# A change to a kernel

A Trainium2 kernel in raw Bass. Each change is traced through the code before it is run; then its result is given, and at the end why.

## The inputs

From the reference program:

~~~python
kernel_name = 'mk_adaln_d2_jaxref_r8_7abfa1'
~~~

The reference program's inputs, by name, type and shape:

~~~text
L0_attn_x: float32 [1, 1024, 256]
L0_attn_Wq: float32 [256, 256]
L0_attn_bq: float32 [256]
L0_attn_Wk: float32 [256, 256]
L0_attn_bk: float32 [256]
L0_attn_Wv: float32 [256, 256]
L0_attn_bv: float32 [256]
L0_attn_Wg: float32 [256, 256]
L0_attn_bg: float32 [256]
L0_attn_Wo: float32 [256, 256]
L0_attn_bo: float32 [256]
L0_ffn_gate_W_packed: int32 [2048, 128]
L0_ffn_gate_scales: float32 [2048, 8]
L0_ffn_up_W_packed: int32 [2048, 128]
L0_ffn_up_scales: float32 [2048, 8]
L0_ffn_down_W_packed: int32 [256, 1024]
L0_ffn_down_scales: float32 [256, 64]
L0_c: float32 [1, 256]
L0_wmod: float32 [256, 1536]
L1_attn_Wq: float32 [256, 256]
L1_attn_bq: float32 [256]
L1_attn_Wk: float32 [256, 256]
L1_attn_bk: float32 [256]
L1_attn_Wv: float32 [256, 256]
L1_attn_bv: float32 [256]
L1_attn_Wo: float32 [256, 256]
L1_attn_bo: float32 [256]
L1_ffn_ln1_w: float32 [256]
L1_ffn_ln2_w: float32 [256]
L1_ffn_Wq: float32 [256, 256]
L1_ffn_Wk: float32 [256, 256]
L1_ffn_Wv: float32 [256, 256]
L1_ffn_Wo: float32 [256, 256]
L1_ffn_A: float32 [256, 16]
L1_ffn_B: float32 [16, 1024]
L1_ffn_W_in_base: float32 [1024, 256]
L1_ffn_W_up_base: float32 [1024, 256]
L1_ffn_W_down: float32 [256, 1024]
L1_c: float32 [1, 256]
L1_wmod: float32 [256, 1536]
~~~

## The kernel

This version passes the check below. Parts that the changes do not touch are left out, as marked.

~~~python
from contextlib import ExitStack
import numpy as np
import concourse.bass as bass
from concourse import mybir
ALU = mybir.AluOpType
ACT = mybir.ActivationFunctionType
AX = mybir.AxisListType.X
F32 = mybir.dt.float32
F32R = mybir.dt.float32r
BF16 = mybir.dt.bfloat16
I32 = mybir.dt.int32
U16 = mybir.dt.uint16
P = 128
T = 1024
D = 256
H = 16
DH = D // H
NT = T // P
KC = D // P
HALF = 512
NH = T // HALF
CHUNK = 64
F0, F1 = 2048, 1024
FC = (F0 // P, F1 // P)
FC_BASE = (0, F0 // P)
R = 16
VW = P + 8
PARTS_ROWS = 96
NEG = -1.0e30
BLOCKS = [(0, 0), (0, 1), (1, 0), (1, 1), (2, 0), (2, 1), (3, 1), (3, 0)]
GROUPS = H // 4
def p1_banks():
    banks = []
    for blk, (g, c) in enumerate(BLOCKS):
        for ch in range(c + 1):
            for qt in range(4 * c, 4 * c + 4):
                w = min(HALF, (qt + 1) * P - ch * HALF)
                k = HALF // w
                for h0 in range(0, 4, k):
                    banks.append((blk, g, c, qt, ch, w, h0, k))
    return banks
BANKS = p1_banks()
BANKS_END = [max(i for i, x in enumerate(BANKS) if x[0] == blk) + 1 for blk in range(len(BLOCKS))]
STEPS = [(blk, g, c, kt) for blk, (g, c) in enumerate(BLOCKS) for kt in range(4 * c + 4)]
STEPS_END = [max(i for i, x in enumerate(STEPS) if x[0] == blk) + 1 for blk in range(len(BLOCKS))]
FULL = [blk for blk, (g, c) in enumerate(BLOCKS) if c == 1]
SPARE = len(STEPS) - 12
def p2_cols(c, kt):
    q0 = max(kt * P, c * HALF)
    return q0, (c + 1) * HALF - q0
def is_diag(c, kt):
    return kt // 4 == c
WT_BANK = (6, 7, 6, 7, 6, 6, 7, 0, 1, 6, 7, 0)
KV_BANK = (2, 3, 6)
RING = 3
def attention_order():
# ... lines 57 to 62 left out
    loaded = [None] * len(BLOCKS)
# ... lines 64 to 67 left out
    def in_ring(what, i, cost):
        nonlocal used, pe
        b = used % RING
        pe = max(pe, freed[b]) + cost
        order.append((what, i, b, holder[b]))
        holder[b] = (what, i)
        used += 1
        return b
    def ready_score():
        if scores == 2 * len(STEPS):
            return None
        i, half = divmod(scores, 2)
        blk = STEPS[i][0]
        if loaded[blk] is None:
            return None
        t = max(pair_free[half], loaded[blk])
        if i >= 2:
            if values < i - 1:
                return None
            t = max(t, value_end[i - 2])
        return t
    def ready_value():
        if values == len(STEPS) or (values, 1) not in ex:
            return None
        blk, _, c, kt = STEPS[values]
        return max(ex[(values, 1)] + hop, copied if kt == 0 else 0.0)
    while values < len(STEPS) or maxima or outs:
        choice = []
        ring = freed[used % RING]
        if maxima:
            choice.append((max(maxima[0][0], ring), 0, "rowmax"))
        if outs:
            choice.append((max(outs[0][0], ring), 1, "out"))
        if banks < len(BANKS):
            choice.append((ring, 2, "max"))
        t = ready_value()
        if t is not None:
            choice.append((t, 3, "value"))
        t = ready_score()
        if t is not None:
            choice.append((t, 4, "score"))
        now = [x for x in choice if x[0] <= pe]
        t, _, what = min(now, key=lambda x: x[1]) if now else min(choice)
        pe = max(pe, t)
        if what == "max":
            blk, g, c, qt, ch, w, h0, k = BANKS[banks]
            b = in_ring("max", banks, k * (w / 2.4 + 14 + 58 * (ch == qt // 4)))
            dve = max(dve, pe + hop) + 157 + 1.04 * k * w
            freed[b] = dve + hop
            banks += 1
            if banks == BANKS_END[blk]:
                if c == 1:
                    dve += 250
                maxima.append((dve + 1700, blk))
        elif what == "rowmax":
            blk = maxima.pop(0)[1]
            b = in_ring("rowmax", blk, 80)
            act = max(act, pe + hop) + 255
            freed[b] = act + hop
            loaded[blk] = act + 3300
        elif what == "out":
            blk = outs.pop(0)[1]
# ... lines 130 to 155 left out
ORDER = attention_order()
def build(nc, a, out):
    ctx = ExitStack()
    with ctx:
        def sb(name, shape, dt=F32):
            return ctx.enter_context(nc.sbuf_tensor(name, shape, dt))
        def sem(name):
            return ctx.enter_context(nc.semaphore(name))
        def overlay(*groups):
            made, most, size = [], 0, {F32: 4, F32R: 4, I32: 4, BF16: 2, U16: 2}
            for group in groups:
                with ExitStack() as e:
                    made.append([e.enter_context(nc.sbuf_tensor(*x)) for x in group])
                most = max(most, sum(int(np.prod(x[1][1:])) * size[x[2]] for x in group))
            sb("hold_" + groups[0][0][0], [P, most // 4], F32)
            return made
# ... lines 172 to 203 left out
        part_sets = [[parts[:, 0], parts[:, 1], other[:, 0], other[:, 1]] for other in (parts2, parts3)]
# ... lines 205 to 247 left out
        psum = ctx.enter_context(nc.psum_tensor("psum", [P, 8, HALF], F32))
        bank = [psum[:, i, :] for i in range(8)]
        scr = nc.dram_tensor("parts_scratch", [4, P, 3, T], BF16, kind="Internal").ap()
        names = """ld_x ld_vec ld_wmod0 ld_wmod0b ld_raw0 ld_bias ld_rope ld_packed ld_scales ld_wmod1
            ld_raw1 ld_raw2 ld_a ld_b
            idz ident_ok const_ok vp_ones kr_ones a_rep_ok b_zero
            silu_c mod_mm mod_cp mod_1 mod_2 mod_ok vec_t vec_ok s4 nib_ok
            wt_t wt_hi wt_lo
            ln_stats ln_mv ln_ve ln_sd ln_rs ln_xn ln_t ln_f ln_hi ln_hl
            pj vj qk_b v_b g_b rp_t1 rp_t2 rp_add el_ex el_f sg
            q_t q_e kv kmd cu oc cd cr ca att_w
            att_t at_e wo_m ysem bt x_upd
            qt sp_h sp_r sp_m sp_l pw qr_ld0 qr_ld1 qr_ld2 qr_ld3 vp_e
            p1_s p1_mx m_max m_step m_t m_c m_ld0 m_ld1 s2 ex pv ob ot at_r
            u_t ss_ok ss_ve ss_sd ss_rs dg rb_m rb_ok a_f a_hi_s woa_m woa_ok ab
            z_m z_ok ha_m mm_f mm_h mm_ok bst h_f h_hi_s h_ok fs
            dq w_sc wf_t wf_h wf_l g_m u_m gl_s it_s it_h it_l fdn out_done""".split()
        names += [f"nat{i}" for i in range(FC[1])]
        S = {n: sem(n) for n in names}
        block = ctx.enter_context(nc.Block())
        @block.sync
        def _(sp):
            def load(dst, src, s):
                sp.dma_start(dst, src).then_inc(S[s], 16)
            xin = a["L0_attn_x"].rearrange("o (t p) d -> p (o t) d", p=P)
            load(x[:, 0:4, :], xin[:, 0:4, :], "ld_x")
# ... lines 274 to 304 left out
            load(a_nat[:, :, :], a["L1_ffn_A"].rearrange("(o p) r -> p o r", p=P), "ld_a")
            sp.wait_ge(S["b_zero"], 1)
            for i in range(3):
                load(b_raw[32 * i:32 * i + R, :], a["L1_ffn_B"], "ld_b")
            sp.wait_ge(S["mod_mm"], 2)
            load(wmod1[:, :, :], a["L1_wmod"].rearrange("(c p) n -> p c n", p=P), "ld_wmod1")
            sp.wait_ge(S["wt_t"], 9)
            for i, n in enumerate("qkvo"):
                load(raw[:, i], a[f"L1_ffn_W{n}"].rearrange("(o p) k -> p o k", p=P), "ld_raw2")
            def parts_out(l, dt):
                for is_k in range(2):
                    w2 = 2 * dt + is_k
                    sp.wait_ge(S["sp_l"], 2 * (4 * l + w2 + 1))
                    sp.dma_start(scr[w2], part_sets[l][w2][:, :, :]).then_inc(S["pw"], 16)
            def spread(l, gp):
                dt, four = divmod(gp, 2)
                if four == 0:
                    sp.wait_ge(S["pw"], 16 * (4 * l + 2 * dt + 2))
                for is_k, (dst, order) in enumerate([(qr, (0, 1, 0, 1, 0, 2)), (kr, (1, 1, 2, 2, 0, 1))]):
                    for slot, part in enumerate(order):
                        sp.dma_start(dst[DH * slot:DH * (slot + 1), 4 * gp:4 * gp + 4, :],
                                     scr[2 * dt + is_k, 4 * DH * four:4 * DH * (four + 1), part, :].rearrange(
                                         "(h d) t -> d h t", d=DH)).then_inc(S[f"qr_ld{gp}"], 16)
            def row_max(l, blk):
                n = len(BLOCKS) * l + blk
                g, c = BLOCKS[blk]
                sp.wait_ge(S["m_c"], n + 1)
                for j in range(4):
                    sp.dma_start(qr[PARTS_ROWS:PARTS_ROWS + 3, 4 * g + j, c * HALF:(c + 1) * HALF],
                                 m3T[12 * j:12 * j + 12, n % 2, :]).then_inc(S[f"m_ld{n % 2}"], 16)
            for l in range(2):
                parts_out(l, 0)
                spread(l, 0)
                spread(l, 1)
                parts_out(l, 1)
                row_max(l, 0)
                spread(l, 2)
                row_max(l, 1)
                spread(l, 3)
                for blk in range(2, len(BLOCKS)):
                    row_max(l, blk)
            sp.wait_ge(S["s2"], 2 * 2 * len(STEPS))
            sp.wait_ge(S["p1_s"], 2 * len(BANKS))
            for f in range(FC[1]):
                for m, n in enumerate(["W_in_base", "W_up_base"]):
                    load(nat[:, m * F0 + f * D:m * F0 + (f + 1) * D],
# ... lines 351 to 354 left out
            for v in range(4):
                sp.wait_ge(S["x_upd"], 12 + v + 1)
                sp.dma_start(xout[:, 2 * v:2 * v + 2, :], x[:, 2 * v:2 * v + 2, :]).then_inc(S["out_done"], 16)
            sp.wait_ge(S["out_done"], 64)
        @block.tensor
        def _(pe):
            def mm3(dst, st_hi, st_lo, mv_hi, mv_lo, first, last):
                pe.matmul(dst, st_hi, mv_hi, start=first, stop=False)
                pe.matmul(dst, st_hi, mv_lo, start=False, stop=False)
                return pe.matmul(dst, st_lo, mv_hi, start=False, stop=last)
            def weight(i, src, split_before=0):
                b = bank[WT_BANK[i]]
                if split_before:
                    pe.wait_ge(S["wt_lo"], split_before)
                for kc in range(KC):
                    for o in range(KC):
                        m = pe.transpose(b[:, kc * D + o * P:kc * D + (o + 1) * P],
                                         src[:, o, kc * P:(kc + 1) * P], ident[:, :])
                m.then_inc(S["wt_t"], 1)
            def layer_norm(n):
                for u in range(4):
                    half, dt = divmod(u, 2)
                    pe.wait_ge(S["ln_xn"], 8 * n + 4 * half + 4)
                    if n == 1 and u == 3:
                        pe.wait_ge(S["mod_cp"], 4)
                    for j in range(4):
                        m = pe.transpose(bank[u][:, j * P:(j + 1) * P],
                                         xn[:, 4 * half + j, dt * P:(dt + 1) * P], ident[:, :])
                    m.then_inc(S["ln_t"], 1)
            def token_major(t, dst, c0, c1):
                for kc in range(KC):
                    m = mm3(dst, h_hi[:, kc, t * P:(t + 1) * P], h_lo[:, kc, t * P:(t + 1) * P],
                            w_hi[:, kc, c0:c1], w_lo[:, kc, c0:c1], kc == 0, kc == KC - 1)
                return m
            def attention_transposes(k):
                for u in range(4):
                    half, dt = divmod(u, 2)
                    pe.wait_ge(S["att_w"], 8 * k + (4 * half + 4 if k == 0 else 8))
                    for j in range(4):
                        m = pe.transpose(bank[(6, 7, 0, 1)[u]][:, j * P:(j + 1) * P],
                                         att[:, 4 * half + j, dt * P:(dt + 1) * P], ident[:, :])
                    m.then_inc(S["att_t"], 1)
            def out_projection(k):
                for u in range(4):
                    half, dt = divmod(u, 2)
                    pe.wait_ge(S["at_e"], 4 * k + 2 * half + 2)
                    for kc in range(KC):
                        m = pe.matmul(bank[2 + u][:, :], woT[k][:, kc, dt * P:(dt + 1) * P],
                                      attT[k][:, kc, half * HALF:(half + 1) * HALF],
                                      start=kc == 0, stop=kc == KC - 1)
                    m.then_inc(S["wo_m"], 1)
            def update(r):
                for v in range(4):
                    pe.wait_ge(S["ysem"], 4 * r + 2 * (v // 2) + 2)
                    if v >= 2:
                        pe.wait_ge(S["x_upd"], 4 * r + v - 1)
                    for j in range(2):
                        for dt in range(KC):
                            m = pe.transpose(bank[6 + v % 2][:, j * D + dt * P:j * D + (dt + 1) * P],
                                             y[:, dt, (2 * v + j) * P:(2 * v + j + 1) * P], ident[:, :])
                    m.then_inc(S["bt"], 1)
# ... lines 416 to 433 left out
            def mlp_in(f, n):
                i, half = divmod(n, 2)
                N = 2 * FC_BASE[f] + n
# ... lines 437 to 459 left out
            def mlp_down(f, n):
                i, half = divmod(n, 2)
                N = 2 * FC_BASE[f] + n
                b = i % 2
                pe.wait_ge(S["it_l"], N + 1)
                for dt in range(KC):
                    w = slice(4 * P + dt * P, 4 * P + (dt + 1) * P)
                    m = mm3(bank[2 * half + dt][:, :], wf_hi[:, b, w], wf_lo[:, b, w],
                            it_hi[:, N % 2, :], it_lo[:, N % 2, :], i == 0, i == FC[f] - 1)
                m.then_inc(S["fdn"], 1)
            def mlp(f):
                units = 2 * FC[f]
                for n in range(units + 1):
                    if n < units:
                        mlp_in(f, n)
                    if n >= 1:
                        mlp_down(f, n - 1)
                    if n % 2 == 0 and n // 2 + 1 < FC[f]:
                        mlp_weights(f, n // 2 + 1)
# ... lines 479 to 481 left out
            def modulation(wmod, l, b, j):
                for kc in range(KC):
                    m = pe.matmul(bank[b][:, j:j + 1], wmod[:, kc, j * P:(j + 1) * P], silc[:, l, kc:kc + 1],
                                  start=kc == 0, stop=kc == KC - 1)
                return m
# ... lines 487 to 511 left out
            def q_transpose(t):
                pe.wait_ge(S["el_f"], t + 1)
                if t >= 2:
                    pe.wait_ge(S["q_e"], t - 1)
                elif t == 0:
                    pe.wait_ge(S["ln_f"], 4)
                for dt in range(KC):
                    m = pe.transpose(bank[t % 2][:, dt * P:(dt + 1) * P], qk[:, t, dt * P:(dt + 1) * P], ident[:, :])
                m.then_inc(S["q_t"], 1)
            def kv_chunk(c):
                t, r = divmod(c, 2)
                rows = slice(CHUNK * r, CHUNK * (r + 1))
                pe.wait_ge(S["el_f"], t + 1)
                if c == 3:
                    pe.wait_ge(S["cu"], 1)
                elif c > 3:
                    pe.wait_ge(S["kmd"], c - 3)
                for f in range(2):
                    m = pe.matmul(bank[KV_BANK[c % 3]][:, f * VW:(f + 1) * VW],
                                  qk[rows, t, D + f * P:D + (f + 1) * P], v1[rows, t, f, :], start=True, stop=True)
                m.then_inc(S["kv"], 1)
            def out_chunk(c):
                t, r = divmod(c, 2)
                rows = slice(CHUNK * r, CHUNK * (r + 1))
                pe.wait_ge(S["cu"], c + 1)
                pe.wait_ge(S["q_e"], t + 1)
                if r == 0 and t >= 2:
                    pe.wait_ge(S["ca"], t - 1)
                for f in range(2):
                    m = pe.matmul(bank[4 + t % 2][rows, f * VW:(f + 1) * VW],
                                  qT[:, f, c * CHUNK:(c + 1) * CHUNK], cum[:, c % 4, f, :], start=True, stop=True)
                m.then_inc(S["oc"], 1)
# ... lines 544 to 590 left out
            for t in range(NT):
                pe.wait_ge(S["ln_hl"], 8 + 2 * (t // 4) + 2)
                if t >= 2:
                    pe.wait_ge(S["qk_b"], 8 + t - 1)
                    pe.wait_ge(S["vp_e"], t - 1)
                token_major(t, bank[4 + 2 * (t % 2)][:, :], 0, 512).then_inc(S["pj"], 1)
                token_major(t, bank[5 + 2 * (t % 2)][:, 0:D], 512, 768).then_inc(S["vj"], 1)
            pe.wait_ge(S["ln_f"], 12)
            for w in range(8):
                dt, is_k, half = w // 4, (w // 2) % 2, w % 2
                pe.wait_ge(S["rp_add"], 8 + 4 * half + 4)
                if w >= 4:
                    pe.wait_ge(S["sp_r"], w - 3)
                for j in range(4):
                    c0 = is_k * D + dt * P
                    m = pe.transpose(bank[w % 4][:, j * P:(j + 1) * P], qk[:, 4 * half + j, c0:c0 + P], ident[:, :])
                m.then_inc(S["qt"], 1)
            def attention(l):
                pe.wait_ge(S["sp_r"], 8 * l + 8)
                pe.wait_ge(S["vp_e"], 8 * l + 8)
                pe.wait_ge(S["kr_ones"], 1)
                pe.wait_ge(S["const_ok"], 1)
                def bank_free(before):
                    if before is None:
                        return
                    what, i = before
                    if what == "max":
                        pe.wait_ge(S["p1_mx"], len(BANKS) * l + i + 1)
                    elif what == "rowmax":
                        pe.wait_ge(S["m_c"], len(BLOCKS) * l + i + 1)
                    else:
                        pe.wait_ge(S["att_w"], 8 * (l + 1) + i + 1)
                groups = []
                for what, i, *at in ORDER:
                    if what == "max":
                        blk, g, c, qt, ch, w, h0, k = BANKS[i]
                        if g not in groups:
                            groups.append(g)
                            pe.wait_ge(S[f"qr_ld{g}"], 16 * 12 * (l + 1))
                        bank_free(at[1])
                        diag = ch == qt // 4
                        for j in range(k):
                            h = 4 * g + h0 + j
                            b = bank[at[0]][:, j * w:(j + 1) * w]
                            m = pe.matmul(b, qr[0:PARTS_ROWS, h, qt * P:(qt + 1) * P],
                                          kr[0:PARTS_ROWS, h, ch * HALF:ch * HALF + w], start=True, stop=not diag)
                            if diag:
                                m = pe.matmul(b[:, w - P:w], identb[:, :], tri[:, :], start=False, stop=True)
                        m.then_inc(S["p1_s"], 1)
                    elif what == "rowmax":
                        n = len(BLOCKS) * l + i
                        pe.wait_ge(S["m_step"], 4 * n + 4)
                        bank_free(at[1])
                        pe.transpose(bank[at[0]][:, :].bitcast(BF16)[0:48, 0:P],
                                     m3[:, n % 2, :, :, :].rearrange("p a b c -> p (a b c)"), identb[:, :]
                                     ).then_inc(S["m_t"], 1)
                    elif what == "score":
                        blk, gp, c, kt = STEPS[i]
                        n = 2 * (len(STEPS) * l + i) + at[0]
                        q0, w = p2_cols(c, kt)
# ... lines 651 to 675 left out
                    elif what == "out":
# ... lines 677 to 681 left out
                        m.then_inc(S["ot"], 1)
                pe.wait_ge(S["p1_mx"], len(BANKS) * (l + 1))
            attention(0)
            attention_transposes(1)
# ... lines 686 to 710 left out
                m.then_inc(S["u_t"], 1)
            for half in range(2):
                pe.wait_ge(S["dg"], 4 * half + 4)
                pe.matmul(bank[4 + half][:, :], ones[:, :], t1[:, half, :], start=True, stop=True
                          ).then_inc(S["rb_m"], 1)
            for w in range(8):
                dt, is_k, half = w // 4, (w // 2) % 2, w % 2
                pe.wait_ge(S["ln_hl"], 12 + 2 * half + 2)
                if w >= 4:
                    pe.wait_ge(S["sp_r"], 8 + w - 3)
                tok = slice(half * HALF, (half + 1) * HALF)
                for kc in range(KC):
                    c0 = is_k * D + dt * P
                    m = mm3(bank[w % 4][:, :], w_hi[:, kc, c0:c0 + P], w_lo[:, kc, c0:c0 + P],
                            h_hi[:, kc, tok], h_lo[:, kc, tok], kc == 0, kc == KC - 1)
                m.then_inc(S["qt"], 1)
            pe.wait_ge(S["rb_ok"], 2)
            for t in range(NT):
                if t >= 2:
                    pe.wait_ge(S["vp_e"], 8 + t - 1)
                token_major(t, bank[5 + 2 * (t % 2)][:, 0:D], 512, 768).then_inc(S["vj"], 1)
            attention(1)
# ... lines 733 to 754 left out
        def _(act):
            def weight_hi(i, dst, off):
                act.wait_ge(S["wt_t"], i + 1)
                act.copy(dst[:, :, off:off + D], bank[WT_BANK[i]][:, :].rearrange("p (c k) -> p c k", c=KC)
                         ).then_inc(S["wt_hi"], 1)
            def layer_norm_std(n):
                act.wait_ge(S["ln_ve"], n + 1)
                act.activation(sd[:, :], ve[:, :], ACT.Sqrt).then_inc(S["ln_sd"], 1)
            def layer_norm_mod(n):
                l, second = divmod(n, 2)
                act.wait_ge(S["mod_ok"], (1, 2, 3, 3)[n])
                for u in range(4):
                    half, dt = divmod(u, 2)
                    act.wait_ge(S["ln_t"], 4 * n + u + 1)
                    act.activation(hT[:, dt, half * HALF:(half + 1) * HALF], bank[u][:, :], ACT.Identity,
                                   scale=onep[:, l, 6 * second + 2 + dt:6 * second + 3 + dt],
                                   bias=mod[:, l, 6 * second + dt:6 * second + dt + 1]).then_inc(S["ln_f"], 1)
            def attention_out(k):
                for u in range(4):
                    half, dt = divmod(u, 2)
                    act.wait_ge(S["att_t"], 4 * k + u + 1)
                    b, dst = bank[(6, 7, 0, 1)[u]], attT[k][:, dt, half * HALF:(half + 1) * HALF]
                    if k == 1:
                        q = act.activation(dst, b[:, :], ACT.Identity, bias=vec[:, 3, dt:dt + 1])
                    else:
                        q = act.copy(dst, b[:, :])
                    q.then_inc(S["at_e"], 1)
            def projected(k):
                act.wait_ge(S["mod_ok"], k + 2)
                for u in range(4):
                    half, dt = divmod(u, 2)
                    act.wait_ge(S["wo_m"], 4 * k + u + 1)
                    act.activation(y[:, dt, half * HALF:(half + 1) * HALF], bank[2 + u][:, :], ACT.Identity,
                                   scale=gate[:, k, 4 + dt:5 + dt], bias=gbo[:, k, dt:dt + 1]).then_inc(S["ysem"], 1)
            def v_copy(l):
                for t in range(NT):
                    act.wait_ge(S["vj"], 8 * (l + 1) + t + 1)
                    if l == 0 and t == 0:
                        act.wait_ge(S["vp_ones"], 1)
                    act.copy(vp[:, t, :, 0:DH], bank[5 + 2 * (t % 2)][:, 0:D].rearrange("p (h d) -> p h d", h=H)
                             ).then_inc(S["vp_e"], 1)
            def split(l):
                def middle(w):
                    act.wait_ge(S["sp_r"], 8 * l + w + 1)
                    n, half = divmod(w, 2)
                    act.copy(part_sets[l][n][:, (1, 2)[n % 2], half * HALF:(half + 1) * HALF], rest[:, w % 2, :]
                             ).then_inc(S["sp_m"], 1)
                for w in range(9):
                    if w < 8:
                        n, half = divmod(w, 2)
                        act.wait_ge(S["qt"], 8 * l + w + 1)
                        if l == 1:
                            act.wait_ge(S["pw"], 16 * (n + 1))
                        act.copy(part_sets[l][n][:, (0, 1)[n % 2], half * HALF:(half + 1) * HALF], bank[w % 4][:, :]
                                 ).then_inc(S["sp_h"], 1)
                    if w >= 1:
                        middle(w - 1)
            def mlp_operand_hi(u):
                half, dt = divmod(u, 2)
                act.wait_ge(S["h_f"], u + 1)
                act.copy(h_hi[:, dt, half * HALF:(half + 1) * HALF], t2[:, u % 2, :]).then_inc(S["h_hi_s"], 1)
            def attention(l):
                for what, i, *at in ORDER:
                    if what == "score":
                        blk, gp, c, kt = STEPS[i]
                        n = 2 * (len(STEPS) * l + i) + at[0]
                        w = p2_cols(c, kt)[1]
                        if i == 0 and at[0] == 0:
                            act.wait_ge(S["pw"], 16 * (4 * l + 4))
                        act.wait_ge(S["s2"], n + 1)
                        if n >= 4:
                            act.wait_ge(S["pv"], n - 3)
                        b = 4 + 2 * at[0]
                        act.activation(pt[:, n % 4, :, 0:w], psum[:, b:b + 2, 0:w], ACT.Exp, scale=0.25
                                       ).then_inc(S["ex"], 1)
                        if l == 1 and at[0] == 1 and i - SPARE in (1, 3, 5, 7):
                            mlp_operand_hi((i - SPARE) // 2)
                    elif what == "rowmax":
                        n = len(BLOCKS) * l + i
                        act.wait_ge(S["m_t"], n + 1)
                        if n >= 2:
# ... lines 836 to 838 left out
                    elif what == "copy":
                        n = 8 * l + i
                        act.wait_ge(S["pv"], 2 * (len(STEPS) * l + STEPS_END[i]))
                        if n >= 2:
                            act.wait_ge(S["ot"], n - 1)
                        act.copy(osb[:, n % 2, :], bank[3][:, :]).then_inc(S["ob"], 1)
            def mlp_weights_hi(f, i):
                n = FC_BASE[f] + i
                if n >= 2:
                    act.wait_ge(S["fdn"], 2 * (n - 1))
                for k, (b, c0, c1) in enumerate([(6, 0, 512), (7, 512, 768)]):
                    act.wait_ge(S["wf_t"], 2 * n + k + 1)
                    act.copy(wf_hi[:, i % 2, c0:c1], bank[b][:, 0:c1 - c0]).then_inc(S["wf_h"], 1)
            def mlp(f, func):
                units = 2 * FC[f]
                for n in range(units + 1):
                    N = 2 * FC_BASE[f] + n
# ... lines 856 to 943 left out
        def _(ve_):
            dve = ve_
            def weight_lo(i, n, off):
                dve.wait_ge(S["wt_hi"], i + 1)
                dve.tensor_tensor(w_lo[:, :, off:off + D], bank[WT_BANK[i]][:, :].rearrange("p (c k) -> p c k", c=KC),
                                  w_hi[:, :, off:off + D].bitcast(F32), ALU.subtract).then_inc(S["wt_lo"], 1)
            def layer_norm_stats(n, t0):
                for t in range(t0, t0 + 2):
                    if n == 0:
                        dve.wait_ge(S["ld_x"], 32)
                    else:
                        dve.wait_ge(S["x_upd"], 4 * (n - 1) + t // 2 + 1)
                    dve.bn_stats(stats[:, t, :], x[:, t, :]).then_inc(S["ln_stats"], 1)
                for t in range(max(t0 - 2, 0), NT if t0 == NT - 2 else t0):
                    dve.wait_ge(S["ln_stats"], 8 * n + t + 1)
                    dve.bn_aggr(mv[:, t, :], stats[:, t, :]).then_inc(S["ln_mv"], 1)
            def layer_norm(n):
                dve.wait_ge(S["ln_mv"], 8 * n + 8)
                dve.tensor_scalar(ve[:, :], mv[:, :, 1], 1e-5, None, ALU.add).then_inc(S["ln_ve"], 1)
                dve.wait_ge(S["ln_sd"], n + 1)
                dve.reciprocal(rs[:, :], sd[:, :]).then_inc(S["ln_rs"], 1)
                dve.wait_ge(S["ln_rs"], n + 1)
                for t in range(NT):
                    dve.tensor_scalar(xn[:, t, :], x[:, t, :], mv[:, t, 0:1], rs[:, t:t + 1],
                                      ALU.subtract, ALU.mult).then_inc(S["ln_xn"], 1)
            def halves(n):
                for u in range(5):
                    if u < 4:
                        half, dt = divmod(u, 2)
                        dve.wait_ge(S["ln_f"], 4 * n + u + 1)
                        tok = slice(half * HALF, (half + 1) * HALF)
                        dve.tensor_copy(h_hi[:, dt, tok], hT[:, dt, tok]).then_inc(S["ln_hi"], 1)
                    if u >= 1:
                        half, dt = divmod(u - 1, 2)
# ... lines 978 to 981 left out
            def modulation_copy(i, l, b, c0, c1):
                dve.wait_ge(S["mod_mm"], i + 1)
                dve.tensor_copy(mod[:, l, c0:c1], bank[b][:, c0:c1]).then_inc(S["mod_cp"], 1)
            def modulation_first():
                modulation_copy(0, 0, 5, 0, 4)
                dve.wait_ge(S["mod_cp"], 1)
                dve.tensor_scalar(onep[:, 0, 0:4], mod[:, 0, 0:4], 1.0, None, ALU.add).then_inc(S["mod_ok"], 1)
# ... lines 989 to 1005 left out
            def pairs(ap, l, i):
                if l == 0:
                    return ap.rearrange("p (h j two) -> p h j two", h=2 * H, two=2)[:, :, :, i]
                return ap.rearrange("p (h two j) -> p h two j", h=2 * H, two=2)[:, :, i, :]
            def rope_cos(l, t):
                dve.wait_ge(S["qk_b"], 8 * l + t + 1)
                if t >= 2:
                    dve.wait_ge(S["el_f" if l == 0 else "rp_add"], t - 1 if l == 0 else 8 + t - 1)
                dve.tensor_tensor(t1[:, t % 2, :].rearrange("p (h d) -> p h d", d=DH),
                                  qk[:, t, :].rearrange("p (h d) -> p h d", d=DH),
                                  rope_c[:, l, t, :].unsqueeze(1).to_broadcast([P, 2 * H, DH]), ALU.mult
                                  ).then_inc(S["rp_t1"], 1)
            def rope_add(l, t):
                dve.wait_ge(S["rp_t1"], 8 * l + t + 1)
                dve.wait_ge(S["rp_t2"], 8 * l + t + 1)
                dve.scalar_tensor_tensor(qk[:, t, :], t1[:, t % 2, :], 1.0 - l, t2[:, t % 2, :], ALU.add, ALU.add
                                         ).then_inc(S["rp_add"], 1)
            def update(r):
                dve.wait_ge(S["ln_xn"], 8 * (r + 1))
                for v in range(4):
                    dve.wait_ge(S["bt"], 4 * r + v + 1)
                    dve.tensor_tensor(x[:, 2 * v:2 * v + 2, :], bank[6 + v % 2][:, :].rearrange("p (t d) -> p t d", t=2),
                                      x[:, 2 * v:2 * v + 2, :], ALU.add).then_inc(S["x_upd"], 1)
                    if r < 3 and v >= 1:
                        layer_norm_stats(r + 1, 2 * v - 2)
                if r < 3:
                    layer_norm_stats(r + 1, 6)
            def split(l):
                for w in range(9):
                    if w < 8:
                        n, half = divmod(w, 2)
                        dve.wait_ge(S["sp_h"], 8 * l + w + 1)
                        if w >= 2:
                            dve.wait_ge(S["sp_l"], 8 * l + w - 1)
                        dve.tensor_tensor(rest[:, w % 2, :], bank[w % 4][:, :],
                                          part_sets[l][n][:, (0, 1)[n % 2], half * HALF:(half + 1) * HALF], ALU.subtract
                                          ).then_inc(S["sp_r"], 1)
                    if w >= 1:
                        n, half = divmod(w - 1, 2)
                        tok = slice(half * HALF, (half + 1) * HALF)
                        dve.wait_ge(S["sp_m"], 8 * l + w)
                        dve.tensor_tensor(part_sets[l][n][:, (2, 0)[n % 2], tok], rest[:, (w - 1) % 2, :],
                                          part_sets[l][n][:, (1, 2)[n % 2], tok], ALU.subtract).then_inc(S["sp_l"], 1)
            def scaled_product(u, w, f_sem, ok_sem, ok_base):
                half, dt = divmod(u, 2)
                tok = slice(half * HALF, (half + 1) * HALF)
                dve.wait_ge(S["rb_ok"], half + 1)
                if u >= 2:
                    dve.wait_ge(S[ok_sem], ok_base + u - 1)
                dve.scalar_tensor_tensor(t2[:, u % 2, :], hT[:, dt, tok], vec[:, w, dt:dt + 1], rb[:, tok],
                                         ALU.mult, ALU.mult).then_inc(S[f_sem], 1)
            def scaled_low(u, hi_sem, ok_sem):
                half, dt = divmod(u, 2)
                tok = slice(half * HALF, (half + 1) * HALF)
                dve.wait_ge(S[hi_sem], u + 1)
                dve.tensor_tensor(h_lo[:, dt, tok], t2[:, u % 2, :], h_hi[:, dt, tok].bitcast(F32),
                                  ALU.subtract).then_inc(S[ok_sem], 1)
            def low_rank_halves():
                dve.wait_ge(S["a_rep_ok"], 2)
                dve.tensor_copy(a_hi[:, :, :], a_rep[:, :, :]).then_inc(S["ab"], 1)
                dve.wait_ge(S["ab"], 1)
                dve.tensor_tensor(a_lo[:, :, :], a_rep[:, :, :], a_hi[:, :, :].bitcast(F32), ALU.subtract
                                  ).then_inc(S["ab"], 1)
                dve.wait_ge(S["ld_b"], 48)
                dve.wait_ge(S["pw"], 16 * 8)
                dve.tensor_copy(b_hi[0:96, :], b_raw[0:96, :]).then_inc(S["bst"], 1)
                dve.wait_ge(S["bst"], 1)
                dve.tensor_tensor(b_hi[32:64, :], b_raw[32:64, :], b_hi[32:64, :].bitcast(F32), ALU.subtract
                                  ).then_inc(S["bst"], 1)
            def mlp_operands(k):
                if k == 0:
                    dve.wait_ge(S["vj"], 24)
                    low_rank_halves()
                elif k <= 8 and k % 2 == 1:
                    scaled_product(k // 2, 6, "h_f", "h_ok", 0)
                elif k <= 8:
                    scaled_low(k // 2 - 1, "h_hi_s", "h_ok")
            def attention(l):
                for what, i, *at in ORDER:
                    if what == "max":
                        n = len(BANKS) * l + i
                        blk, g, c, qt, ch, w, h0, k = BANKS[i]
                        nb = len(BLOCKS) * l + blk
                        dve.wait_ge(S["p1_s"], n + 1)
                        if i == (BANKS_END[blk - 1] if blk else 0) and nb >= 2:
# ... lines 1091 to 1100 left out
                    elif what == "out":
# ... lines 1102 to 1106 left out
                        b = bank[at[0]][:, :].rearrange("p (t h d) -> p t h d", t=4, h=4)
                        dve.reciprocal(rd[:, :, :], b[:, :, :, DH]).then_inc(S["at_r"], 1)
                        dve.wait_ge(S["at_r"], n + 1)
                        dve.tensor_tensor(att[:, 4 * c:4 * c + 4, 4 * gp * DH:4 * (gp + 1) * DH].rearrange(
                            "p t (h d) -> p t h d", h=4), b[:, :, :, 0:DH],
                            rd[:, :, :].unsqueeze(3).to_broadcast([P, 4, 4, DH]), ALU.mult).then_inc(S["att_w"], 1)
            def dequantise_bits(i):
                g2 = packed[:, 0:2 * F0].bitcast(U16).rearrange("p (m f k two) -> p m f k two", m=2, f=FC[0], two=2)
# ... lines 1115 to 1128 left out
            def dequantise_value(i):
                dve.wait_ge(S["dq"], 5 * i + 2)
                dve.tensor_scalar(nib[:, :, :], nib[:, :, :], 0x3E00, None, ALU.bitwise_or).then_inc(S["dq"], 1)
                dve.wait_ge(S["dq"], 5 * i + 3)
                dve.tensor_scalar(dbl[:, :, :], nib[:, :, :].bitcast(BF16), 2.0, -0.25, ALU.mult, ALU.add
                                  ).then_inc(S["dq"], 1)
                dve.wait_ge(S["dq"], 5 * i + 4)
                dve.tensor_tensor(dbl[:, :, :], dbl[:, :, :], nib[:, :, :].bitcast(BF16), ALU.min
                                  ).then_inc(S["dq"], 1)
                dve.wait_ge(S["dq"], 5 * i + 5)
                dve.tensor_tensor(nib[:, :, :], dbl[:, :, :].bitcast(U16), sgn[:, :, :], ALU.bitwise_or
                                  ).then_inc(S["nib_ok"], 1)
            def mlp_weights_lo(f, i):
                n = FC_BASE[f] + i
                if n >= 2:
                    dve.wait_ge(S["fdn"], 2 * (n - 1))
                for k, (b, c0, c1) in enumerate([(6, 0, 512), (7, 512, 768)]):
                    dve.wait_ge(S["wf_h"], 2 * n + k + 1)
                    dve.tensor_tensor(wf_lo[:, i % 2, c0:c1], bank[b][:, 0:c1 - c0],
                                      wf_hi[:, i % 2, c0:c1].bitcast(F32), ALU.subtract).then_inc(S["wf_l"], 1)
            def mlp(f):
                units = 2 * FC[f]
                for n in range(units):
                    N = 2 * FC_BASE[f] + n
# ... lines 1153 to 1172 left out
            def elu_add(t):
                dve.wait_ge(S["el_ex"], t + 1)
                dve.scalar_tensor_tensor(qk[:, t, :], t1[:, t % 2, :], 1.0, qk[:, t, :], ALU.min, ALU.max
                                         ).then_inc(S["el_f"], 1)
# ... lines 1177 to 1192 left out
            def denominators(t):
                dve.wait_ge(S["oc"], 2 * t + 2)
                if t:
                    dve.wait_ge(S["cr"], t)
                b = bank[4 + t % 2][:, 0:2 * VW].rearrange("p (f e) -> p f e", f=2)
                dve.tensor_scalar(rc[:, 0, :, :], b[:, :, P:VW], 1e-6, None, ALU.add).then_inc(S["cd"], 1)
            def reciprocals(t):
                dve.wait_ge(S["cd"], t + 1)
                if t:
                    dve.wait_ge(S["ca"], t)
                dve.reciprocal(rc[:, 1, :, :], rc[:, 0, :, :]).then_inc(S["cr"], 1)
            def normalise(t):
                dve.wait_ge(S["cr"], t + 1)
                b = bank[4 + t % 2][:, 0:2 * VW].rearrange("p (f e) -> p f e", f=2)
                dve.tensor_tensor(att[:, t, :].rearrange("p (f h d) -> p f h d", f=2, h=8),
                                  b[:, :, 0:P].rearrange("p f (h d) -> p f h d", h=8),
                                  rc[:, 1, :, :].unsqueeze(3).to_broadcast([P, 2, 8, DH]), ALU.mult
                                  ).then_inc(S["ca"], 1)
# ... lines 1211 to 1289 left out
            for half in range(2):
# ... lines 1291 to 1295 left out
                tok = slice(half * HALF, (half + 1) * HALF)
                dve.tensor_copy(m_hi[0:96, tok], t2[0:96, half, :]).then_inc(S["mm_h"], 1)
                dve.wait_ge(S["mm_h"], half + 1)
                dve.tensor_tensor(m_hi[64:96, tok], t2[64:96, half, :], m_hi[64:96, tok].bitcast(F32), ALU.subtract
                                  ).then_inc(S["mm_ok"], 1)
            mlp(1)
            for u in range(4):
                half, dt = divmod(u, 2)
                dve.wait_ge(S["fdn"], 2 * (FC[0] + FC[1]) - 1 + half)
                tok = slice(half * HALF, (half + 1) * HALF)
                dve.tensor_tensor(hT[:, dt, tok], bank[u][:, :], hT[:, dt, tok], ALU.add).then_inc(S["fs"], 1)
            update(3)
        @block.gpsimd
        def _(pool):
# ... lines 1310 to 1319 left out
            pool.affine_select(out=blocks, in_=blocks, compare_op=ALU.is_ge, fill=0.0, base=0,
                               pattern=[[-DH, 8], [0, DH]], channel_multiplier=1).then_inc(S["idz"], 1)
            pool.affine_select(out=bd[:, P:VW], in_=bd[:, P:VW], compare_op=ALU.is_ge, fill=0.0, base=0,
                               pattern=[[-DH, 8]], channel_multiplier=1).then_inc(S["idz"], 1)
            pool.affine_select(out=tri[:, :], in_=tri[:, :], compare_op=ALU.is_ge, fill=NEG, base=0,
                               pattern=[[-1, P]], channel_multiplier=1).then_inc(S["idz"], 1)
# ... lines 1326 to 1328 left out
            pool.affine_select(out=bd[:, P:VW], in_=bd[:, P:VW], compare_op=ALU.is_ge, fill=0.0, base=DH - 1,
                               pattern=[[DH, 8]], channel_multiplier=-1).then_inc(S["const_ok"], 1)
            pool.memset(b_raw[0:96, :], 0.0).then_inc(S["b_zero"], 1)
            pool.memset(a_rep[:, :, :], 0.0).then_inc(S["a_rep_ok"], 1)
# ... lines 1333 to 1358 left out
            def mlp(f):
                def scale(i):
                    pool.wait_ge(S["nib_ok"], i + 1)
                    if i >= 2:
                        pool.wait_ge(S["wf_t"], 2 * (i - 1))
                    for m in range(3):
                        src = nib[:, :, m * P:(m + 1) * P].bitcast(BF16).rearrange("p n (b j) -> p b j n", b=8)
                        q = pool.tensor_tensor(
                            wd[:, i % 2, m * D:(m + 1) * D].rearrange("p (b j n) -> p b j n", b=8, n=2), src,
                            scales[:, m, i, :].unsqueeze(2).unsqueeze(3).to_broadcast([P, 8, 16, 2]), ALU.mult)
                    q.then_inc(S["w_sc"], 1)
# ... lines 1370 to 1375 left out
                for n in range(2 * FC[f]):
                    N = 2 * FC_BASE[f] + n
# ... lines 1378 to 1392 left out
            def attention(l):
                for blk, (g, c) in enumerate(BLOCKS):
                    n = len(BLOCKS) * l + blk
                    b = n % 2
                    if c:
                        pool.wait_ge(S["m_max"], len(FULL) * l + FULL.index(blk) + 1)
                    else:
                        pool.wait_ge(S["p1_mx"], len(BANKS) * l + BANKS_END[blk])
                    if n >= 2:
                        pool.wait_ge(S["m_t"], n - 1)
# ... lines 1403 to 1414 left out
def rope_tables():
    f = np.float32
    cos, sin = np.zeros((2, T, DH), f), np.zeros((2, T, DH), f)
    inv = (f(1.0) / np.power(f(10000.0), np.arange(0, DH, 2, dtype=f) / f(DH))).astype(f)
    ang = np.arange(T, dtype=f)[:, None] * inv[None, :]
    cos[0, :, 0::2] = cos[0, :, 1::2] = np.cos(ang)
    sin[0, :, 0::2], sin[0, :, 1::2] = -np.sin(ang), np.sin(ang)
    theta = np.power(f(10000.0), f(-2.0) * np.arange(DH // 2, dtype=f) / f(DH)).astype(f)
    ang = np.arange(1, T + 1, dtype=f)[:, None] * theta[None, :]
    cos[1, :, :8] = cos[1, :, 8:] = np.cos(ang)
    sin[1, :, :8], sin[1, :, 8:] = -np.sin(ang), np.sin(ang)
    return cos, sin
_INS = ["L0_attn_x", "L0_attn_Wq", "L0_attn_bq", "L0_attn_Wk", "L0_attn_bk", "L0_attn_Wv", "L0_attn_bv", "L0_attn_Wg",
# ... lines 1428 to 1432 left out
def kernel(**inputs):
# ... lines 1434 to 1441 left out
    for name, arr in [*given.items(), ("rope_cos", cos), ("rope_sin", sin)]:
        arrays[f"in_{name}"] = arr
        args[name] = nc.dram_tensor(f"in_{name}", arr.shape, _mybir.dt.from_np(arr.dtype), kind="ExternalInput").ap()
    out = nc.dram_tensor("out_0", (1, T, D), _mybir.dt.float32, kind="ExternalOutput").ap()
# ... lines 1446 to 1449 left out
~~~

## The check

Each version is built for the chip and then run in the instruction-level simulator with its race detector on. The run must end, and the outputs must be finite and agree with the reference within bounds. A version can fail by a data race, a semaphore race, a deadlock, NaN or inf, wrong values, a read of memory that it has not written, or a refusal by the build. The simulator fills memory that was never written with NaN and refuses most reads of bytes that still belong to an earlier tile. The race detector takes semaphore waits and drains, with what follows from them, as order. Queue order serves between TensorE's matmuls and transposes, except in the row-tile case below; on another engine it does not order a compute instruction's write after an earlier compute instruction's read, whatever the distance. It also counts as data races, when nothing orders them, two engines on one PSUM bank and 32-partition quadrant, reads included; two matmuls from different row tiles of one tiling mode into one bank and quadrant; and two Pool instructions in which different Q7 cores both read or both write the same 16 partitions, the cores being counted from each operand's start partition. A wait on an engine's compute instruction covers its earlier compute instructions. Most reads of SBUF or PSUM bytes last written under another tensor's name are refused, padding included.

## Change 1, to the kernel above

~~~diff
--- before.py
+++ after.py
@@ -27,8 +27,8 @@
 VW = P + 8
 PARTS_ROWS = 96
 NEG = -1.0e30
-BLOCKS = [(0, 0), (0, 1), (1, 0), (1, 1), (2, 0), (2, 1), (3, 1), (3, 0)]
 GROUPS = H // 4
+BLOCKS = [(g, c) for c in range(NH) for g in range(GROUPS)]
 def p1_banks():
     banks = []
     for blk, (g, c) in enumerate(BLOCKS):
@@ -102,10 +102,10 @@
             choice.append((ring, 2, "max"))
         t = ready_value()
         if t is not None:
-            choice.append((t, 3, "value"))
+            choice.append((t, 4, "value"))
         t = ready_score()
         if t is not None:
-            choice.append((t, 4, "score"))
+            choice.append((t, 3, "score"))
         now = [x for x in choice if x[0] <= pe]
         t, _, what = min(now, key=lambda x: x[1]) if now else min(choice)
         pe = max(pe, t)
@@ -311,20 +311,20 @@
             sp.wait_ge(S["wt_t"], 9)
             for i, n in enumerate("qkvo"):
                 load(raw[:, i], a[f"L1_ffn_W{n}"].rearrange("(o p) k -> p o k", p=P), "ld_raw2")
-            def parts_out(l, dt):
+            def parts_out(l, half, dt):
                 for is_k in range(2):
                     w2 = 2 * dt + is_k
-                    sp.wait_ge(S["sp_l"], 2 * (4 * l + w2 + 1))
-                    sp.dma_start(scr[w2], part_sets[l][w2][:, :, :]).then_inc(S["pw"], 16)
-            def spread(l, gp):
-                dt, four = divmod(gp, 2)
-                if four == 0:
-                    sp.wait_ge(S["pw"], 16 * (4 * l + 2 * dt + 2))
+                    tok = slice(half * HALF, (half + 1) * HALF)
+                    sp.wait_ge(S["sp_l"], 8 * l + 4 * half + w2 + 1)
+                    sp.dma_start(scr[w2, :, :, tok], part_sets[l][w2][:, :, tok]).then_inc(S["pw"], 16)
+            def spread(l, half, dt):
+                tok = slice(half * HALF, (half + 1) * HALF)
+                sp.wait_ge(S["pw"], 16 * (8 * l + 4 * half + 2 * dt + 2))
                 for is_k, (dst, order) in enumerate([(qr, (0, 1, 0, 1, 0, 2)), (kr, (1, 1, 2, 2, 0, 1))]):
                     for slot, part in enumerate(order):
-                        sp.dma_start(dst[DH * slot:DH * (slot + 1), 4 * gp:4 * gp + 4, :],
-                                     scr[2 * dt + is_k, 4 * DH * four:4 * DH * (four + 1), part, :].rearrange(
-                                         "(h d) t -> d h t", d=DH)).then_inc(S[f"qr_ld{gp}"], 16)
+                        sp.dma_start(dst[slot:PARTS_ROWS:6, 8 * dt:8 * dt + 8, tok],
+                                     scr[2 * dt + is_k, :, part, tok].rearrange("(h d) t -> d h t", d=DH)
+                                     ).then_inc(S[f"qr_ld{2 * half + dt}"], 16)
             def row_max(l, blk):
                 n = len(BLOCKS) * l + blk
                 g, c = BLOCKS[blk]
@@ -333,15 +333,18 @@
                     sp.dma_start(qr[PARTS_ROWS:PARTS_ROWS + 3, 4 * g + j, c * HALF:(c + 1) * HALF],
                                  m3T[12 * j:12 * j + 12, n % 2, :]).then_inc(S[f"m_ld{n % 2}"], 16)
             for l in range(2):
-                parts_out(l, 0)
-                spread(l, 0)
-                spread(l, 1)
-                parts_out(l, 1)
+                parts_out(l, 0, 0)
+                spread(l, 0, 0)
+                parts_out(l, 0, 1)
+                spread(l, 0, 1)
+                parts_out(l, 1, 0)
+                parts_out(l, 1, 1)
                 row_max(l, 0)
-                spread(l, 2)
+                spread(l, 1, 0)
                 row_max(l, 1)
-                spread(l, 3)
-                for blk in range(2, len(BLOCKS)):
+                row_max(l, 2)
+                spread(l, 1, 1)
+                for blk in range(3, len(BLOCKS)):
                     row_max(l, blk)
             sp.wait_ge(S["s2"], 2 * 2 * len(STEPS))
             sp.wait_ge(S["p1_s"], 2 * len(BANKS))
@@ -597,7 +600,7 @@
                 token_major(t, bank[5 + 2 * (t % 2)][:, 0:D], 512, 768).then_inc(S["vj"], 1)
             pe.wait_ge(S["ln_f"], 12)
             for w in range(8):
-                dt, is_k, half = w // 4, (w // 2) % 2, w % 2
+                half, dt, is_k = w // 4, (w // 2) % 2, w % 2
                 pe.wait_ge(S["rp_add"], 8 + 4 * half + 4)
                 if w >= 4:
                     pe.wait_ge(S["sp_r"], w - 3)
@@ -620,13 +623,13 @@
                         pe.wait_ge(S["m_c"], len(BLOCKS) * l + i + 1)
                     else:
                         pe.wait_ge(S["att_w"], 8 * (l + 1) + i + 1)
-                groups = []
+                loaded = []
                 for what, i, *at in ORDER:
                     if what == "max":
                         blk, g, c, qt, ch, w, h0, k = BANKS[i]
-                        if g not in groups:
-                            groups.append(g)
-                            pe.wait_ge(S[f"qr_ld{g}"], 16 * 12 * (l + 1))
+                        if (g // 2, c) not in loaded:
+                            loaded.append((g // 2, c))
+                            pe.wait_ge(S[f"qr_ld{2 * c + g // 2}"], 16 * 12 * (l + 1))
                         bank_free(at[1])
                         diag = ch == qt // 4
                         for j in range(k):
@@ -714,7 +717,7 @@
                 pe.matmul(bank[4 + half][:, :], ones[:, :], t1[:, half, :], start=True, stop=True
                           ).then_inc(S["rb_m"], 1)
             for w in range(8):
-                dt, is_k, half = w // 4, (w // 2) % 2, w % 2
+                half, dt, is_k = w // 4, (w // 2) % 2, w % 2
                 pe.wait_ge(S["ln_hl"], 12 + 2 * half + 2)
                 if w >= 4:
                     pe.wait_ge(S["sp_r"], 8 + w - 3)
@@ -796,15 +799,15 @@
             def split(l):
                 def middle(w):
                     act.wait_ge(S["sp_r"], 8 * l + w + 1)
-                    n, half = divmod(w, 2)
+                    half, n = divmod(w, 4)
                     act.copy(part_sets[l][n][:, (1, 2)[n % 2], half * HALF:(half + 1) * HALF], rest[:, w % 2, :]
                              ).then_inc(S["sp_m"], 1)
                 for w in range(9):
                     if w < 8:
-                        n, half = divmod(w, 2)
+                        half, n = divmod(w, 4)
                         act.wait_ge(S["qt"], 8 * l + w + 1)
-                        if l == 1:
-                            act.wait_ge(S["pw"], 16 * (n + 1))
+                        if l == 1 and w == 0:
+                            act.wait_ge(S["pw"], 16 * 8)
                         act.copy(part_sets[l][n][:, (0, 1)[n % 2], half * HALF:(half + 1) * HALF], bank[w % 4][:, :]
                                  ).then_inc(S["sp_h"], 1)
                     if w >= 1:
@@ -820,7 +823,7 @@
                         n = 2 * (len(STEPS) * l + i) + at[0]
                         w = p2_cols(c, kt)[1]
                         if i == 0 and at[0] == 0:
-                            act.wait_ge(S["pw"], 16 * (4 * l + 4))
+                            act.wait_ge(S["pw"], 16 * (8 * l + 8))
                         act.wait_ge(S["s2"], n + 1)
                         if n >= 4:
                             act.wait_ge(S["pv"], n - 3)
@@ -1033,7 +1036,7 @@
             def split(l):
                 for w in range(9):
                     if w < 8:
-                        n, half = divmod(w, 2)
+                        half, n = divmod(w, 4)
                         dve.wait_ge(S["sp_h"], 8 * l + w + 1)
                         if w >= 2:
                             dve.wait_ge(S["sp_l"], 8 * l + w - 1)
@@ -1041,7 +1044,7 @@
                                           part_sets[l][n][:, (0, 1)[n % 2], half * HALF:(half + 1) * HALF], ALU.subtract
                                           ).then_inc(S["sp_r"], 1)
                     if w >= 1:
-                        n, half = divmod(w - 1, 2)
+                        half, n = divmod(w - 1, 4)
                         tok = slice(half * HALF, (half + 1) * HALF)
                         dve.wait_ge(S["sp_m"], 8 * l + w)
                         dve.tensor_tensor(part_sets[l][n][:, (2, 0)[n % 2], tok], rest[:, (w - 1) % 2, :],
@@ -1067,7 +1070,7 @@
                 dve.tensor_tensor(a_lo[:, :, :], a_rep[:, :, :], a_hi[:, :, :].bitcast(F32), ALU.subtract
                                   ).then_inc(S["ab"], 1)
                 dve.wait_ge(S["ld_b"], 48)
-                dve.wait_ge(S["pw"], 16 * 8)
+                dve.wait_ge(S["pw"], 16 * 16)
                 dve.tensor_copy(b_hi[0:96, :], b_raw[0:96, :]).then_inc(S["bst"], 1)
                 dve.wait_ge(S["bst"], 1)
                 dve.tensor_tensor(b_hi[32:64, :], b_raw[32:64, :], b_hi[32:64, :].bitcast(F32), ALU.subtract
~~~

### Trace

1. The diff, hunk by hunk.
- `BLOCKS` becomes (0,0),(1,0),(2,0),(3,0),(0,1),(1,1),(2,1),(3,1). `BANKS`, `STEPS`, `FULL` and `ORDER` are rebuilt from it.
- The scheduler's ranks of "value" and "score" are swapped.
- `parts_out` and `spread` now take a token half. Touched: `scr`, `part_sets`, `qr`, `kr`, `pw`, `sp_l`, `qr_ld0..3`, and partitions `slot:96:6`.
- The SP layer loop has a new order of `parts_out`, `spread` and `row_max`.
- PE `qt` loops (both layers): w now means half, dt, is_k.
- PE attention: the wait is on `qr_ld{2*c+g//2}`.
- ACT and DVE `split`: `half, n = divmod(w, 4)`, and ACT waits `pw` 128 once in layer 1.
- ACT attention and DVE `low_rank_halves`: `pw` targets 16*(8l+8) and 256.

2. Block order and derived lists. The new list has 8 entries. With c=0 each block has 4 steps, with c=1 each has 8, so `STEPS` has 16+32=48 as before and `SPARE` is 36. `FULL` is [4,5,6,7], and Pool's `FULL.index(blk)` follows it. Does a c=1 block use keys not yet waited for? The c=0 blocks come first, and they wait on `qr_ld0` (g=0) and `qr_ld1` (g=2). Block 4 adds `qr_ld2` and block 6 adds `qr_ld3`. All key halves are covered for the row maxima.

3. Rank swap. Could "score" run ahead for ever? `ready_score` returns None when `values < i - 1`, so scores lead values by a bounded number. The runtime engines all follow the same `ORDER`. Parts of `attention_order` are left out; the visible bounds hold.

4. Split numbering. PE transposes w=0..3 of half 0 as (dt,is_k) = (0,q),(0,k),(1,q),(1,k), which are n=0..3 with n=2*dt+is_k. ACT and DVE use the same divmod(w,4). At w=4 half=1 and n=0; at w=7 n=3. Bank w%4 is reused at w=4 only after `sp_r` 1, the DVE subtraction, which itself follows ACT's copy through `sp_h`. In DVE's trailing part w-1 is decoded alike. `rest[:, w % 2]` is guarded by `sp_l` 8l+w-1 as before. The numbering agrees.

5. `sp_l` targets. Piece half, w2 is the increment number 8l+4*half+w2+1. For l=0, half=1, w2=0 this is 5, and the fifth `sp_l` comes from w=4. For l=1, half=1, w2=3 it is 16. Right in every trip tried, and one DVE increment per piece.

6. Shapes of the spread. `dst[slot:96:6, 8*dt:8*dt+8, tok]` has 16 partitions, 8 heads, 512 tokens. The source `scr[2*dt+is_k, :, part, tok]` is [128,512], rearranged to d=16, h=8, t=512. Both sides match. Slot 5 ends on partition 95. Row 6*d+slot is used alike for `qr` and `kr`, so the 96-row contraction still pairs the same products. Does a stride of six partitions break the DMA rule? The DMA page's warning concerns non-leading dims that step partitions; here the leading dim does, and the later dims stay in the row.

7. `qr_ld` counts. Each of the four semaphores gets 2*6=12 DMAs per layer, that is 192. PE waits 16*12*(l+1). The waits ask for every increment issued on that semaphore so far, so partial counts cannot satisfy them.

8. SP order and deadlock. `spread(l,1,0)` sits behind `row_max(l,0)`, and block 4 on PE needs it. Does PE issue rowmax 0 before the first max of block 4? A c=0 block has 1+2+4+4=11 banks, about 7 µs in the DVE model; rowmax 0 is ready about 1.7 µs after block 0's maxima, and the scheduler gives it rank 0. Three more blocks stand in front of block 4. Rowmaxes 1 and 2 are likewise due before block 6, which needs `qr_ld3`. No cycle appears.

9. `pw` counts on SP, layer 0. `parts_out(0,0,0)` issues DMAs 1 and 2; `spread(0,0,0)` waits 16*(0+0+0+2)=32, all issued. `parts_out(0,0,1)` brings 4; `spread(0,0,1)` waits 64, all issued. Then `parts_out(0,1,0)` issues DMAs 5 and 6, and `parts_out(0,1,1)` issues 7 and 8 with no `pw` wait between. After `row_max(0,0)`, `spread(0,1,0)` waits 16*(0+4+0+2)=96, although 128 increments are outstanding or landed. Can 96 be met without DMAs 5 and 6? Once 64 is known, any 32 of the 64 increments from DMAs 5 to 8 suffice, for example 7 and 8 in full.

10. Does anything order 5 and 6 before the increments of 7 and 8? SP waits only `sp_l` 7 and 8, DVE events unrelated to DMA landing. The Trainium skill's DMA page states that completion is not FIFO per issuing engine, and that a wait on a semaphore shared by DMAs in flight can pass on a later DMA's increments. The issue order on SP therefore does not close it.

11. Could `row_max(0,0)` supply the order? Its wait is `m_c` 1, made by ACT after PE's rowmax 0. That chain goes through max banks of block 0, which wait `qr_ld0`, loaded from DMAs 1 and 2. ACT's `pw` 128 wait stands at score step 0, and a score needs `loaded[blk]`, set by rowmax; so ACT's rowmax 0 comes earlier. The few lines left out of ACT's rowmax branch sit after `if n >= 2:`. Nothing visible orders DMAs 5 and 6 before the spread.

12. Consequence and repetition. The spread then reads `scr[0]` and `scr[1]` for tokens 512..1023 with their writes unordered, a DRAM read-after-write risk as well. In layer 1 the same wait is 16*14 with 16 issued. `spread(l,1,1)` waits 128 or 256, all issued, and is sound.

13. Remaining `pw` waits. ACT's 128 before score 0 equals everything issued, since DMA 9 needs `sp_l` 9 of layer 1. The layer 1 split's 128 and DVE's 256 are totals too. The old code's SP waits were 32 of 2 and 64 of 4, always full totals.

14. Weighing. Deadlock, shapes and numbering closed. What stays open is the 96 wait on `pw`, which increments of DMAs 5 to 8 can meet in different mixes, in every schedule where 7 and 8 are issued before 5 and 6 are known complete. It is met first as a semaphore race at that wait; the unordered read of `scr` follows from the same fault and ranks second. The forecast is a semaphore race.

Verdict before the run: it fails with a semaphore race (chance of passing: 6 in 100).

### Result

The version failed with a semaphore race.

~~~text
SemaphoreRace: SP (I-147) waits for semaphore $176 pw >= 96, which can be met by SP (I-134) (incremented it to 80), SP (I-136) (incremented it to 96) and also by SP (I-138) (incremented it to 112), SP (I-140) (incremented it to 128): on hardware the wait may pass after either.
~~~

## Trying a fix

Steps 9 and 10 found this fault. SP (I-147) is the layer 0 wait of `spread(l, 1, 0)` for 96; I-134 and I-136 are DMAs 5 and 6, while I-138 and I-140 are DMAs 7 and 8, already issued. The wait must ask for all eight.

~~~diff
--- before.py
+++ after.py
@@ -320,5 +320,5 @@
             def spread(l, half, dt):
                 tok = slice(half * HALF, (half + 1) * HALF)
-                sp.wait_ge(S["pw"], 16 * (8 * l + 4 * half + 2 * dt + 2))
+                sp.wait_ge(S["pw"], 16 * (8 * l + (8 if half else 2 * dt + 2)))
                 for is_k, (dst, order) in enumerate([(qr, (0, 1, 0, 1, 0, 2)), (kr, (1, 1, 2, 2, 0, 1))]):
                     for slot, part in enumerate(order):
~~~

The `pw` waits on SP become 32, 64, 128, 128, then 160, 192, 256, 256, each the full total issued by then, in both layers. The `sp_l` waits for all eight pieces already stand before `row_max(l, 0)`, so the larger target adds no dependency on later work and no deadlock. What remains is a second fault hidden by the first, perhaps in left-out lines that depend on the new block order or in the six-partition stride. Chance of passing: 80 in 100.

The patched version passed the check.

The run confirms that the wait for all eight DMAs removes the race; the patched version was not run on a chip. It cures the fault but adds order: `spread(l, 1, 0)` also waits for DMAs 7 and 8, whose `scr` pieces it does not read. "The wait must ask for all eight" is too strong: a semaphore for each `dt` (with the other `pw` waits split to match), or `parts_out(l, 1, 1)` placed after that spread, would also remove this race.

## Why change 1 failed

A wait on a semaphore that DMAs in flight share proves only a count. The DMA page of the Trainium skill says that completion is not FIFO per issuing engine, so here, with all eight DMAs of the layer issued, only the full total shows which data has landed. Before the change SP always reached that total before it issued the next `parts_out`. On a chip the spread could read stale `scr` bytes (not run).

The trace in hindsight. The forecast was right, by the right cause: steps 9 and 10 hold, and so does the layer 1 count of step 12, 16*14 = 224 with 256 issued. Step 3's sentence that the engines all follow `ORDER` is too wide: PE, ACT and DVE walk it, while Pool walks `BLOCKS` and SP runs a fixed list of `parts_out`, `spread` and `row_max` calls. Step 8 rested on the scheduler's timing model, parts of which are left out, and step 3 on visible bounds; the patched version keeps those lines and passes, which settles the deadlock doubt for the check. Step 11 leaned on ACT lines partly left out. The unordered read of `scr` that step 12 describes and step 14 ranks second comes from the same fault, and the check did not report it in the patched version.

To carry over. When DMAs on one semaphore are split or reordered, count for each wait how many increments may have been issued there before it passes. A target below that total, and above what the waiting engine already knows to have landed, can be met by the wrong DMA, unless the increments beyond the target are ordered after those that it counts. Otherwise a separate semaphore, a later issue of the other DMAs, or a wait for the full total removes the race.
